# A change to a kernel

A Trainium2 kernel in raw Bass. Each change is traced through the code before it is run; then its result is given, and at the end why.

## The inputs

From the reference program:

~~~python
kernel_name = 'mk_gnn_resnorm_d4_gnn_r8_66ef4c'
~~~

The reference program's inputs, by name, type and shape:

~~~text
x: float32 [6250, 128]
src: int32 [100000]
dst: int32 [100000]
edge_type_32: int32 [100000]
edge_weight: float32 [100000]
L0_gnn_W_lin: float32 [128, 128]
L0_gnn_b_lin: float32 [128]
L0_gnn_W_att: float32 [256, 4]
L0_gnn_b_att: float32 [4]
L1_gnn_W1: float32 [128, 128]
L1_gnn_b1: float32 [128]
L1_gnn_W2: float32 [128, 128]
L1_gnn_b2: float32 [128]
L2_gnn_W_r: float32 [32, 128, 128]
L2_gnn_Wq_w: float32 [128, 128]
L2_gnn_Wq_b: float32 [128]
L2_gnn_Wk_w: float32 [384, 128]
L2_gnn_Wk_b: float32 [128]
L2_gnn_rule_emb: float32 [100, 128]
L2_gnn_bias: float32 [128]
L2_gnn_ln_gamma: float32 [128]
L2_gnn_ln_beta: float32 [128]
L2_gnn_rule_ids: int32 [4]
L3_gnn_W: float32 [128, 128]
L3_gnn_a_src: float32 [128]
L3_gnn_a_dst: float32 [128]
L3_gnn_bias: float32 [128]
~~~

## The kernel

This version passes the check below. Parts that the changes do not touch are left out, as marked.

~~~python
from contextlib import ExitStack
import concourse.bass as bass
from concourse import mybir
P = 128
D = 128
N_NODES = 6250
N_EDGES = 100000
HEADS = 4
TYPES = 32
RULES = 4
NB = 50
NP = P * NB
NREAL = N_NODES // NB
NC = 784
EP = P * NC
EFULL = N_EDGES // NC
EREST = N_EDGES - EFULL * NC
U = 8
STEPS = NC // (2 * U)
PAD_NODE = NP - 1
WIDE = 1024
ROWS = EP // WIDE
RFULL = N_EDGES // WIDE
RREST = N_EDGES - RFULL * WIDE
# ... lines 25 to 27 left out
TALLY = 16
# ... lines 29 to 36 left out
I32 = mybir.dt.int32
AX = mybir.AxisListType.X
class Space:
    def __init__(self, nc, name):
        self.nc, self.name, self.ctx, self.sems = nc, name, ExitStack(), []
# ... lines 42 to 49 left out
    def sb(self, name, shape, dt=F32):
        return self.ctx.enter_context(self.nc.sbuf_tensor(f"{self.name}_{name}", shape, dt))
    def ps(self, name, shape, dt=F32):
        return self.ctx.enter_context(self.nc.psum_tensor(f"{self.name}_{name}", shape, dt))
    def sem(self, name):
        self.sems.append(self.nc.alloc_semaphore(f"{self.name}_{name}"))
        return self.sems[-1]
    def block(self):
        return self.nc.Block()
def rounds(nc, eng, count):
    e = eng.engine
    return nc.Fori(0, count, engines=(e,), head_slot={e: 0})
def hold(eng, sem, value):
    eng.wait_ge(sem, value)
    eng.nop(nofuse=True)
class Chain:
    def __init__(self, eng, sem):
        self.eng, self.sem, self.n, self.step, self.per, self.k = eng, sem, 0, None, 0, 0
    def loop(self, step, per):
        self.step, self.per, self.k = step, per, 0
    def end(self, count):
        assert self.k == self.per, (self.k, self.per)
        self.n += count * self.per
# ... lines 73 to 88 left out
def bc_mid(ap, n):
    return ap.unsqueeze(1).to_broadcast([ap.shape[0], n, ap.shape[1]])
def bc_last(ap, n):
    return ap.unsqueeze(2).to_broadcast([ap.shape[0], ap.shape[1], n])
def bc_last3(ap, n):
    return ap.unsqueeze(3).to_broadcast([ap.shape[0], ap.shape[1], ap.shape[2], n])
def col(ap2, lo, n):
    return ap2[:, bass.ds(lo, n)]
def rounded(dve, chain, out, src, scale, shift):
# ... lines 98 to 107 stand in the diff
        vs, tot, offd = s.sem("vs"), s.sem("tot"), s.sem("offd")
        with s.block() as block:
            @block.vector
            def _(eng):
                v = nc.vector
                chain = Chain(eng, vs)
                v.tensor_tensor_scan(upto[:], g.ones[:, 0:NB], count, 0.0, ALU.mult, ALU.add).then_inc(tot, 1)
                eng.wait_ge(tot, 1)
                eng.wait_ge(offd, 1)
                chain(v.tensor_tensor(upto[:], upto[:], count, ALU.subtract))
# ... lines 118 to 128 left out
def network_steps():
    inner = WIDE.bit_length() - 1
    outer = P.bit_length() - 1
    steps = []
    def straight(block):
        while block > 1:
            steps.append(("straight", block, False))
            block //= 2
    for k in range(1, inner + 1):
        steps.append(("flip", 2 ** k, False))
        straight(2 ** (k - 1))
    for k in range(1, outer + 1):
        steps.append(("across", 0, False))
        steps.append(("flip", 2 ** k, True))
        straight(2 ** (k - 1))
        steps.append(("back", k if k < outer else None, False))
        straight(WIDE)
    return steps
class Network:
    def __init__(self, nc, s, g, keys, pay=None):
        self.nc, self.g, self.keys, self.pay = nc, g, keys, pay
        self.turn = [s.ps(f"turn{q}", [P, 4, P]) for q in range(2)]
        self.ranked, self.turned, self.stood = s.sem("ranked"), s.sem("turned"), s.sem("stood")
        if pay:
            self.pturn = [s.ps(f"pturn{q}", [P, 4, P]) for q in range(2)]
            self.mask = s.sb("mask", [P, 2, WIDE // 2])
            self.masked, self.copied, self.paid = s.sem("masked"), s.sem("copied"), s.sem("paid")
            self.pturned, self.pstood = s.sem("pturned"), s.sem("pstood")
        self.steps = network_steps()
        self.stages = sum(k in ("flip", "straight") for k, _, _ in self.steps)
        self.turns = len(self.steps) - self.stages
        self.result = len(self.steps) % 2
    def on_vector(self, eng, fill):
        v, n, t = self.nc.vector, 0, 0
        for at, (kind, arg, negated) in enumerate(self.steps):
            a, b = self.keys[at % 2], self.keys[1 - at % 2]
            if kind in ("across", "back"):
                fill(t)
                eng.wait_ge(self.turned, 2 * t + 1)
                if kind == "across":
                    v.tensor_copy(b[:, 0:WIDE // 2], self.turn[0][:].rearrange("p u q -> p (u q)")).then_inc(self.stood, 1)
                else:
                    for q in range(2):
                        eng.wait_ge(self.turned, 2 * t + q + 1)
                        c = slice(q * WIDE // 2, (q + 1) * WIDE // 2)
                        flat = self.turn[q][:].rearrange("p u q -> p (u q)")
                        if arg is None:
                            v.tensor_copy(b[:, c], flat).then_inc(self.stood, 1)
                        else:
                            v.tensor_scalar(b[:, c], flat, self.g.signs[:, arg:arg + 1], None, ALU.mult).then_inc(self.stood, 1)
# ... lines 179 to 184 left out
            lo, hi = halves(a, arg, kind == "flip")
            new_lo, new_hi = halves(b, arg, kind == "flip")
            if self.pay:
# ... lines 188 to 190 left out
                if negated:
                    v.scalar_tensor_tensor(mask, hi, -1.0, lo, ALU.mult, ALU.is_lt).then_inc(self.masked, 1)
                else:
                    v.tensor_tensor(mask, hi, lo, ALU.is_lt).then_inc(self.masked, 1)
            if negated:
                v.scalar_tensor_tensor(new_lo, hi, -1.0, lo, ALU.mult, ALU.min).then_inc(self.ranked, 1)
                v.scalar_tensor_tensor(new_hi, hi, -1.0, lo, ALU.mult, ALU.max).then_inc(self.ranked, 1)
            else:
                v.tensor_tensor(new_lo, hi, lo, ALU.min).then_inc(self.ranked, 1)
                v.tensor_tensor(new_hi, hi, lo, ALU.max).then_inc(self.ranked, 1)
            n += 1
            if self.pay:
                w_lo, w_hi = halves(self.pay[at % 2], arg, kind == "flip")
                new_w_lo, new_w_hi = halves(self.pay[1 - at % 2], arg, kind == "flip")
                swap = mask.bitcast(I32)
# ... lines 206 to 209 left out
    def on_tensor(self, pe, fill):
        n, t = 0, 0
        for at, (kind, _, _) in enumerate(self.steps):
            if kind not in ("across", "back"):
                n += 1
                continue
            pe.wait_ge(self.ranked, 2 * n)
            if t:
                pe.wait_ge(self.stood, 2 * t)
            for q in range(2):
                for u in range(4):
                    c = (4 * q + u) * P
                    mm = self.nc.tensor.transpose(self.turn[q][:, u], self.keys[at % 2][:, c:c + P], self.g.ident[:])
                mm.then_inc(self.turned, 1)
            if self.pay:
                pe.wait_ge(self.paid, 2 * n)
                if t:
                    pe.wait_ge(self.pstood, 2 * t)
                for q in range(2):
                    for u in range(4):
                        c = (4 * q + u) * P
                        mm = self.nc.tensor.transpose(self.pturn[q][:, u], self.pay[at % 2][:, c:c + P], self.g.ident[:])
                    mm.then_inc(self.pturned, 1)
            fill(t)
            t += 1
    def on_scalar(self, act):
        n, t = 0, 0
        half = WIDE // 2
        for at, (kind, _, _) in enumerate(self.steps):
            if kind in ("across", "back"):
                if kind == "across":
                    act.wait_ge(self.turned, 2 * t + 2)
                    self.nc.scalar.copy(self.keys[1 - at % 2][:, half:WIDE], self.turn[1][:].rearrange("p u q -> p (u q)")).then_inc(self.stood, 1)
                if self.pay:
                    for q in range(2):
                        act.wait_ge(self.pturned, 2 * t + q + 1)
                        self.nc.scalar.copy(self.pay[1 - at % 2][:, q * half:(q + 1) * half],
                                            self.pturn[q][:].rearrange("p u q -> p (u q)")).then_inc(self.pstood, 1)
                t += 1
            else:
                if self.pay:
                    if n:
                        act.wait_ge(self.paid, 2 * n)
                    if t:
# ... lines 254 to 283 stand in the diff
    def take(self, eng, count):
        eng.wait_ge(self.counted, 1)
        self.nc.vector.tensor_copy(count, self.table[:])
def pack(v, chain, key, top, low, tmp, sign):
    chain(v.tensor_scalar(tmp, top, float(KEY0), None, ALU.add))
# ... lines 289 to 307 stand in the diff
        xT = s.sb("xT", [P, 2, 3, P])
# ... lines 309 to 315 stand in the diff
        tpd, xt, pmd, taken, compact = (s.sem(n) for n in ("tpd", "xt", "pmd", "taken", "compact"))
        kept, fetched, decoded, sjs = s.sem("kept"), s.sem("fetched"), s.sem("decoded"), s.sem("sjs")
        zs = [(g.spread_s, 4), (g.spread_0, 4), (g.spread_3, 4)]
        arrays = (a["src"], a["dst"], a["edge_type_32"], a["edge_weight"])
        with s.block() as block:
            @block.gpsimd
# ... lines 322 to 361 stand in the diff
                v.tensor_scalar(src_s, back[:], -float(KEY0), None, ALU.add)
            @block.tensor
            def _(pe):
                t = nc.tensor
                pe.wait_ge(set_up, 1)
                pe.wait_ge(weights, 16 * 5)
                t.transpose(tp[:, 0], w[:, 0:D], g.ident[:]).then_inc(tpd, 1)
                pe.wait_ge(w_ready, 1)
                t.matmul(tp[:, 1, 0:2 * HEADS], wT[:], att[:].rearrange("p t h -> p (t h)"), start=True, stop=True)
# ... lines 371 to 377 stand in the diff
                    for u, b in enumerate(groups[k]):
                        mm = t.transpose(tp[:, u], g.x[:, b, :], g.ident[:])
                    mm.then_inc(tpd, 1)
                turn(0)
                for k, group in enumerate(groups):
                    if k + 1 < len(groups):
                        turn(k + 1)
                    pe.wait_ge(xt, k + 1)
                    if k >= 2:
                        pe.wait_ge(taken, k - 1)
                    for u, b in enumerate(group):
# ... lines 389 to 398 stand in the diff
                c.copy(w[:, D:W8], tp[:, 1, 0:2 * HEADS]).then_inc(b_ready, 1)
                c.copy(brow[:, D:W8], tp[0:1, 2, 0:2 * HEADS]).then_inc(b_ready, 1)
                def take(k):
                    act.wait_ge(pmd, k + 1)
                    c.copy(rows[:, groups[k][0]:groups[k][-1] + 1, 0:W8], pm[k % 2][:, 0:len(groups[k])]).then_inc(taken, 1)
                for k, group in enumerate(groups):
                    act.wait_ge(tpd, k + 3)
                    if k >= 2:
                        act.wait_ge(pmd, k - 1)
                    c.copy(xT[:, k % 2, 0:len(group)], tp[:, 0:len(group)]).then_inc(xt, 1)
                    if k:
                        take(k - 1)
                take(len(groups) - 1)
                act.wait_ge(taken, len(groups))
                c.copy(sjn, rows[:, :, D + HEADS:W8]).then_inc(compact, 1)
# ... lines 414 to 423 stand in the diff
                sp.dma_start(att[:], a["L0_gnn_W_att"].rearrange("(t k) h -> k t h", t=2)).then_inc(weights, 16)
# ... lines 425 to 438 stand in the diff
                        size = min(U * QROW, NC * n - at)
                        sp.dma_start(flat[:, at:at + size], g.zero[:, 0:size]).then_inc(filled, 16)
                sp.wait_ge(compact, 1)
                sp.dma_start(by_nodes(g.scores0), sjn).then_inc(sjs, 16)
                sp.wait_ge(net.ranked, 2 * net.stages)
                sp.dma_start(g.sorted_a.rearrange("(p j) -> p j", j=WIDE), keys[net.result][0:ROWS, :].bitcast(I32)).then_inc(kept, 16)
# ... lines 445 to 464 stand in the diff
            def _(pool):
                for j in range(NC):
                    nc.gpsimd.indirect_dma_start(out=sj[:, j, :], out_offset=None, in_=g.scores0,
                                                 in_offset=bass.IndirectOffsetOnAxis(ap=at_dst[:, j:j + 1], axis=0)).then_inc(got[j % 2], 16)
                for h in range(2):
                    pool.wait_ge(got[h], 16 * NC // 2)
            @block.vector
# ... lines 472 to 490 stand in the diff
                chain(v.tensor_scalar(part[:], back[:], MID, TYPES - 1, ALU.logical_shift_right, ALU.bitwise_and))
                chain(v.tensor_copy(g.type[:], part[:]))
                chain(v.tensor_scalar(part[:], back[:], HIGH, None, ALU.logical_shift_right))
# ... lines 494 to 508 stand in the diff
                sp.wait_ge(net.ranked, 2 * net.stages)
                sp.dma_start(g.sorted_d.rearrange("(p j) -> p j", j=WIDE), keys[net.result][0:ROWS, :].bitcast(I32)).then_inc(kept, 16)
                sp.wait_ge(net.paid, 2 * net.stages)
                sp.dma_start(g.sorted_w.rearrange("(p j) -> p j", j=WIDE), pay[net.result][0:ROWS, :]).then_inc(kept, 16)
                sp.wait_ge(kept, 16 * 2)
                sp.dma_start(back[:], g.sorted_d.rearrange("(p j) -> p j", j=NC)).then_inc(fetched, 16)
                sp.dma_start(g.weight[:], g.sorted_w.rearrange("(p j) -> p j", j=NC)).then_inc(fetched, 16)
                sp.wait_ge(filled, 16 * (NC // U))
                sp.wait_ge(fetched, 16 * 2)
def mark_segments(nc, name, g, key, keep, keep_back, full, full_back, keep_max=None, keep_back_max=None):
    with Space(nc, name) as s:
        edge = s.sb("edge", [P, 4])
        rows = s.ps("rows", [1, 4, P])
        bc = s.ps("bc", [P, 2, P])
        row = s.sb("row", [1, 4, P])
        nbr = s.ps("nbr", [P, 2])
        mm1, mm2, mm3, vs, a1, a2 = (s.sem(n) for n in ("m1", "m2", "m3", "vs", "a1", "a2"))
        with s.block() as block:
            @block.vector
            def _(eng):
                v = nc.vector
                chain = Chain(eng, vs)
                v.tensor_copy(edge[:, 0:1], key[:, 0:1])
                v.tensor_copy(edge[:, 1:2], key[:, NC - 1:NC]).then_inc(a1, 1)
                v.tensor_tensor(keep[:, 1:NC], key[:, 1:NC], key[:, 0:NC - 1], ALU.is_equal)
                chain(v.tensor_tensor(keep_back[:, 0:NC - 1], key[:, 1:NC], key[:, 0:NC - 1], ALU.is_equal))
                eng.wait_ge(mm1, 1)
                chain(v.memset(row[:], -1.0))
                v.tensor_copy(row[:, 0, 1:P], rows[:, 1, 0:P - 1])
                v.tensor_copy(row[:, 1, 0:P - 1], rows[:, 0, 1:P]).then_inc(a2, 1)
                eng.wait_ge(mm2, 1)
                v.tensor_tensor(keep[:, 0:1], key[:, 0:1], nbr[:, 0:1], ALU.is_equal)
                chain(v.tensor_tensor(keep_back[:, NC - 1:NC], key[:, NC - 1:NC], nbr[:, 1:2], ALU.is_equal))
# ... lines 542 to 547 left out
            def _(pe):
                pe.wait_ge(a1, 1)
                for k in range(2):
                    mm = nc.tensor.matmul(rows[:, k, :], edge[:, k:k + 1], g.ident[:], start=True, stop=True)
                mm.then_inc(mm1, 1)
                pe.wait_ge(a2, 1)
                for k in range(2):
                    mm = nc.tensor.matmul(nbr[:, k:k + 1], row[0:1, k, :], g.ones[0:1, 0:1], start=True, stop=True)
                mm.then_inc(mm2, 1)
                pe.wait_ge(a2, 2)
                for k in range(2):
                    mm = nc.tensor.matmul(bc[:, k, :], edge[:, 2 + k:3 + k].to_broadcast([P, P]), g.ident[:], start=True, stop=True)
                mm.then_inc(mm3, 1)
def segment_scan(nc, name, g, vals, outs, keep, full, op, reverse=False):
# ... lines 562 to 564 left out
    with Space(nc, name) as s:
        last = s.sb("last", [P, W])
        lastT = s.ps("lastT", [W, P])
# ... lines 568 to 570 left out
        back = s.ps("back", [P, W])
        init = s.sb("init", [P, W])
        factor, draft = s.sb("factor", [P, NC]), s.sb("draft", [P, NC])
        vs, a1, m1, a2, m2 = (s.sem(n) for n in ("vs", "a1", "m1", "a2", "m2"))
# ... lines 575 to 577 left out
        with s.block() as block:
            @block.vector
            def _(eng):
                v = nc.vector
                chain = Chain(eng, vs)
# ... lines 583 to 609 left out
def segment_total(nc, name, g, order, vals, outs, op):
    segment_scan(nc, name + "f", g, vals, outs, order.keep[:], order.full, op)
    with Space(nc, name) as s:
        isend = s.sb("isend", [P, NC])
        vs = s.sem("vs")
        with s.block() as block:
            @block.vector
            def _(eng):
                v = nc.vector
                chain = Chain(eng, vs)
# ... lines 620 to 623 left out
def node_ends(nc, name, g, o, count, start, dst_side):
    with Space(nc, name) as s:
# ... lines 626 to 630 left out
        vs, io, made, wrote, got = (s.sem(n) for n in ("vs", "io", "made", "wrote", "got"))
        with s.block() as block:
            @block.gpsimd
            def _(pool):
                nc.gpsimd.iota(nid[:], pattern=[[1, NB]], base=EP, channel_multiplier=NB).then_inc(io, 1)
            @block.vector
            def _(eng):
# ... lines 638 to 644 left out
                eng.wait_ge(io, 1)
# ... lines 646 to 663 left out
class Order:
    def __init__(self, s, name):
        self.keep = s.sb(name + "keep", [P, NC])
        self.keep_back = s.sb(name + "keepb", [P, NC])
        self.full = s.sb(name + "full", [P, P])
        self.full_back = s.sb(name + "fullb", [P, P])
        self.some = s.sb(name + "some", [P, NB])
        self.span = s.sb(name + "span", [P, NB])
        self.end_i = s.sb(name + "endi", [P, NB], I32)
        self.start_i = s.sb(name + "starti", [P, NB], I32)
# ... lines 674 to 683 left out
def spread_scalars(nc, name, g, order, nodes, width, table, first_key, zeros, outs):
    with Space(nc, name) as s:
        wide = s.sb("wide", [P, NC, width])
# ... lines 687 to 689 left out
        with s.block() as block:
# ... lines 691 to 698 left out
            def _(pool):
                for b in range(NB):
                    nc.gpsimd.indirect_dma_start(out=zeros, out_offset=bass.IndirectOffsetOnAxis(ap=order.start_i[:, b:b + 1], axis=0),
                                                 in_=nodes[:, b, :], in_offset=None).then_inc(sent, 16)
# ... lines 703 to 708 left out
            def _(sp):
                sp.dma_start(table.rearrange("(p b) w -> p b w", b=NB), nodes).then_inc(stored, 16)
                sp.wait_ge(sent, 16 * NB)
                sp.dma_start(wide[:], zeros[0:EP, :].rearrange("(p j) w -> p j w", j=NC)).then_inc(ls, 16)
                sp.wait_ge(ls, 16)
                sp.wait_ge(stored, 16)
RING = 4
ACCS = 3
def sum_messages(nc, name, g, order, table, width, index, weigh):
    with Space(nc, name) as s:
        rows = s.sb("rows", [P, RING, U, width])
# ... lines 720 to 774 left out
class Weighed:
    act = None
    def __init__(self, weight):
        self.weight = weight
    def __call__(self, nc, s, us, es, weighed, order, rows, msg):
        self.rows, self.msg, self.v, self.order, self.weighed = rows, msg, nc.vector, order, weighed
# ... lines 781 to 785 left out
    def weigh(self, eng, chain, k, r, m):
        self.v.tensor_tensor(self.msg[:, m], self.rows[:, r, :, 0:D], bc_last(self.weight[:, batch(k)], D), ALU.mult).then_inc(self.weighed, 1)
        eng.wait_ge(self.weighed, k + 1)
class Attended0(Weighed):
    def __init__(self, sj):
        self.sj = sj
# ... lines 792 to 796 left out
    def weigh(self, eng, chain, k, r, m):
        v, a, b, rows = self.v, self.a, self.b, self.rows
        sj = self.sj[:, :, batch(k)].rearrange("p w j -> p j w")
        chain(v.tensor_tensor(a[:, m], rows[:, r, :, D:D + 4], sj, ALU.add))
        chain(v.scalar_tensor_tensor(b[:, m], a[:, m], 0.2, a[:, m], ALU.mult, ALU.max))
        v.tensor_tensor(a[:, m], b[:, m], rows[:, r, :, D + 4:D + 8], ALU.subtract).then_inc(self.us, 1)
# ... lines 803 to 811 left out
class Online3:
    def __init__(self, sd, most, total):
        self.sd, self.most, self.total = sd, most, total
    def __call__(self, nc, s, us, es, weighed, order, rows, msg):
        self.nc, self.us, self.es = nc, us, es
        self.rows, self.msg, self.v, self.order, self.weighed = rows, msg, nc.vector, order, weighed
# ... lines 818 to 832 left out
    def weigh(self, eng, chain, k, r, h):
# ... lines 834 to 844 left out
        v.tensor_tensor(self.msg[:, h], self.rows[:, r, :, 0:D], bc_last(x[:, h, 1], D), ALU.mult).then_inc(self.weighed, 1)
# ... lines 846 to 852 left out
def finish_sum(nc, name, g, order, agg, online=None):
    with Space(nc, name) as s:
# ... lines 855 to 864 left out
        vs, m1, a1, m2, a2, ld, picked, made, us, es = (s.sem(n) for n in ("vs", "m1", "a1", "m2", "a2", "ld", "picked", "made", "us", "es"))
        got = [s.sem(f"got{k}") for k in range(NB // CHUNK)]
        parts = 3 if online else 1
        with s.block() as block:
# ... lines 869 to 878 left out
            def _(pe):
# ... lines 880 to 882 left out
                nc.tensor.transpose(tailT[:], g.tail[:], g.ident[:]).then_inc(m1, 1)
                pe.wait_ge(a1, 1)
                for k in range(parts):
                    mm = nc.tensor.transpose(carryT[:, k], carry[:, k], g.ident[:])
                mm.then_inc(m2, 1)
# ... lines 888 to 897 left out
            def _(eng):
# ... lines 899 to 933 left out
                for b in range(NB):
                    if b >= 4:
                        add(b - 4)
                    v.tensor_scalar(pick[:, b % 4], by_node[:, :, b], g.part[:, 0:1], None, ALU.is_equal).then_inc(picked, 1)
# ... lines 938 to 942 left out
def layernorm(nc, name, y, sq, eps_tile, gamma=None, beta=None, relu=False):
    with Space(nc, name) as s:
        m, r = s.sb("m", [P, NB]), s.sb("r", [P, NB])
        vs, asked, root = s.sem("vs"), s.sem("asked"), s.sem("root")
# ... lines 947 to 974 left out
def node_loop(nc, s, source, stages):
    K = len(stages)
    pe_done, dve_done, vs, feed = s.sem("ped"), s.sem("dved"), s.sem("nvs"), s.sem("feed")
# ... lines 978 to 1006 left out
def load_weights(nc, name, pairs):
    with Space(nc, name) as s:
        ld = s.sem("ld")
        with s.block() as block:
            @block.sync
            def _(sp):
                for dst, src in pairs:
                    sp.dma_start(dst, src).then_inc(ld, 16)
# ... lines 1015 to 1019 left out
def project_and_score(nc, name, g, w, bias_bc, att, n_att, out, scores):
    with Space(nc, name) as s:
# ... lines 1022 to 1028 left out
        def take(chain, b, h):
            if bias_bc is None:
                chain(v.tensor_copy(o[:, h], pm[h][:]))
            else:
                chain(v.tensor_tensor(o[:, h], pm[h][:], bias_bc, ALU.add))
            return v.tensor_copy(xcol(out, b), o[:, h])
# ... lines 1035 to 1044 left out
def layer0(nc, g, O, a, rows, sjn, sj, src_s, count_src, start_src):
    with Space(nc, "l0") as s:
# ... lines 1047 to 1053 left out
        with Space(nc, "l0b") as q:
# ... lines 1055 to 1062 left out
            both = q.sb("both", [P, NC, 8])
            vs, asked, made = q.sem("vs"), q.sem("asked"), q.sem("made")
# ... lines 1065 to 1091 left out
            nodes = q.sb("nodes", [P, NB, 8])
# ... lines 1093 to 1105 left out
        with Space(nc, "l0f") as q:
# ... lines 1107 to 1109 left out
            vs = q.sem("vs")
# ... lines 1111 to 1134 left out
        py = [s.ps(f"py{h}", [P, P]) for h in range(2)]
# ... lines 1136 to 1148 left out
def relation_tables(nc, name, g, a, wr, krv):
    with Space(nc, name) as s:
        wk2, wk3, kb = s.sb("wk2", [P, D]), s.sb("wk3", [P, D]), s.sb("kb", [P, 1])
        ids, rows = s.sb("ids", [RULES, 1], I32), s.sb("rows", [RULES, D])
        hr, rT = s.sb("hr", [P, TYPES]), s.sb("rT", [P, RULES])
        p1, p2, p3 = s.ps("p1", [P, RULES]), s.ps("p2", [P, TYPES]), s.ps("p3", [P, RULES])
        ld, got, vs, m1, a1, m2 = (s.sem(n) for n in ("ld", "got", "vs", "m1", "a1", "m2"))
        with s.block() as block:
# ... lines 1157 to 1180 left out
            def _(pe):
                pe.wait_ge(got, 16)
                nc.tensor.transpose(p1[:], rows[:], g.ident[0:RULES, 0:RULES]).then_inc(m1, 1)
# ... lines 1184 to 1187 left out
def scores_and_projections(nc, name, g, order, base, qv, xT, wr):
    banks, wide = 8, TYPES * D // 8
    assert STEPS == NB - 1
    with Space(nc, name) as s:
# ... lines 1192 to 1202 left out
        vs, fi, fg = s.sem("vs"), s.sem("fi"), s.sem("fg")
# ... lines 1204 to 1206 left out
        with s.block() as block:
            @block.vector
            def _(eng):
# ... lines 1210 to 1212 left out
                for h in range(2):
                    v.tensor_copy(idx[:, h], g.src[:, U * h:U * h + U]).then_inc(idx_ready[h], 1)
                v.tensor_copy(part[:, 0, 0:1], g.dst[:, 0:1]).then_inc(fi, 1)
                eng.wait_ge(fg, 16)
                for i in range(STEPS):
                    chain.loop(i, 2 * (2 * U + 6))
                    for h in range(2):
# ... lines 1220 to 1239 left out
                        v.tensor_copy(idx[:, h], g.src[:, bass.ds(i * 16 + 16 + 8 * h, U)]).then_inc(idx_ready[h], 1)
            @block.tensor
            def _(pe):
                def column():
                    for k in range(banks):
                        nc.tensor.matmul(bank[k][:], fed[:], wr[:, k * wide:(k + 1) * wide], start=True, stop=True).then_inc(multiplied, 1)
# ... lines 1246 to 1251 left out
            def _(act):
                table = g.proj.rearrange("(p b r) f -> p (b r f)", b=NB, r=TYPES)
# ... lines 1254 to 1257 left out
                for i in range(STEPS):
                    for h in range(2):
                        hold(act, stored[h], i * 16 + 16)
                        for k in range(4 * h, 4 * h + 4):
                            hold(act, multiplied, i * 8 + (k + 1))
                            nc.scalar.copy(proj[:, k * wide:(k + 1) * wide], bank[k][:]).then_inc(copied, 1)
# ... lines 1264 to 1267 left out
                for h in range(2):
                    act.wait_ge(stored[h], 16 * NB)
                    for k in range(4 * h, 4 * h + 4):
                        act.wait_ge(multiplied, 8 * (NB - 1) + k + 1)
                        nc.scalar.copy(proj[:, k * wide:(k + 1) * wide], bank[k][:]).then_inc(copied, 1)
                    act.wait_ge(copied, 8 * (NB - 1) + 4 * h + 4)
                    lo = (NB - 1) * TYPES * D + h * part_wide
                    act.dma_start(table[:, lo:lo + part_wide], proj[:, h * part_wide:(h + 1) * part_wide]).then_inc(stored[h], 16)
# ... lines 1276 to 1296 left out
def layer2(nc, g, O, a):
    with Space(nc, "l2") as s:
        ready0 = s.sem("ready0")
        base, qv = s.sb("base", [P, NC]), s.sb("qv", [P, RULES, NC])
# ... lines 1301 to 1303 left out
        with Space(nc, "l2a") as q:
# ... lines 1305 to 1311 left out
            with Space(nc, "l2n") as t_:
# ... lines 1313 to 1322 left out
                def take(c, b, h):
                    v.tensor_copy(xcol(kn, b), qk[h][:, 1])
                    return v.tensor_tensor(qn[:, bass.ds(b, 1), 0:D].rearrange("p o f -> p (o f)"), qk[h][:, 0], bq[:], ALU.add)
# ... lines 1326 to 1348 left out
        with Space(nc, "l2b") as q:
            key, mx = q.sb("key", [P, NC]), q.sb("mx", [P, NC])
# ... lines 1351 to 1362 left out
            vs, asked, made = q.sem("vs"), q.sem("asked"), q.sem("made")
# ... lines 1364 to 1395 left out
    with Space(nc, "l2f") as s:
# ... lines 1397 to 1401 left out
        add_nodes(nc, "l2c", agg[:], bc_mid(bias[:], NB))
        layernorm(nc, "l2d", agg[:], sq[:], g.eps[:], gamma[:], beta[:], relu=True)
        add_nodes(nc, "l2e", g.x[:], agg[:])
        layernorm(nc, "l2g", g.x[:], sq[:], g.eps[:])
def layer3(nc, g, O, a):
    with Space(nc, "l3") as s:
# ... lines 1408 to 1423 left out
        with Space(nc, "l3b") as q:
            sd = q.sb("sd", [P, NC])
            both = q.sb("both", [P, NC, 4])
            spread_scalars(nc, "l3d", g, O.dst, sn[:], 4, g.scores0, g.dst[:, 0:1], g.spread_3, [None, sd[:]])
# ... lines 1428 to 1431 left out
            sum_messages(nc, "l3z", g, O.dst, g.table3, D + 4, g.src, Online3(sd, both, both))
# ... lines 1433 to 1437 left out
            gather_at_nodes(nc, "l3h", g.stats4, O.dst.end_i, stat, 4)
        agg = s.sb("agg", [P, NB, D])
        carried = s.sb("carried", [P, NB, D + 2])
        finish_sum(nc, "l3y", g, O.dst, agg, online=(ends[:, 0:1], ends[:, 1:2], carried))
# ... lines 1442 to 1444 left out
        vs, asked, made = s.sem("vs"), s.sem("asked"), s.sem("made")
        with s.block() as block:
            @block.vector
            def _(eng):
                v = nc.vector
                chain = Chain(eng, vs)
# ... lines 1451 to 1456 left out
                known(fe[:], stat[:, :, 0], O.dst.some[:])
                known(fc[:], carried[:, :, D + 1], O.dst.span[:])
# ... lines 1459 to 1477 left out
                chain(v.tensor_tensor(agg[:], agg[:], bc_mid(bias[:], NB), ALU.add))
# ... lines 1479 to 1486 left out
        layernorm(nc, "l3n", g.x[:], agg[:], g.eps[:])
class Shared:
    pass
def kernel_body(nc, a, out, layers=4):
    with Space(nc, "g") as s:
# ... lines 1492 to 1494 left out
        g.sorted_a, g.sorted_d, g.sorted_w = dram("sorted_a", (EP,), I32), dram("sorted_d", (EP,), I32), dram("sorted_w", (EP,))
# ... lines 1496 to 1503 left out
        g.zmat, g.ones, g.iota, g.ident, g.after = (s.sb(n, [P, P]) for n in ("zmat", "ones", "iota", "ident", "after"))
        g.part, g.eps, g.tail, g.signs = s.sb("part", [P, 1]), s.sb("eps", [P, 1]), s.sb("tail", [P, D]), s.sb("signs", [P, 8])
        g.src, g.dst = s.sb("src", [P, NC + 16]), s.sb("dst", [P, NC + 16])
        g.type, g.weight = s.sb("type", [P, NC]), s.sb("weight", [P, NC])
        O.dst = Order(s, "do")
        with Space(nc, "first") as f:
            rows, sjn, sj = f.sb("rows", [P, NB, ROW0]), f.sb("sjn", [P, NB, HEADS]), f.sb("sj", [P, NC, HEADS])
            src_s, count_src, start_src = f.sb("srcs", [P, NC]), f.sb("csrc", [P, NB]), f.sb("ssrc", [P, NB])
            with Space(nc, "prep") as q:
                g.zero, g.steps = q.sb("zero", [P, U * QROW]), q.sb("steps", [P, P, TALLY], BF16)
                count_dst, start_dst = q.sb("cdst", [P, NB]), q.sb("sdst", [P, NB])
# ... lines 1515 to 1522 stand in the diff
                node_ends(nc, "de", g, O.dst, count_dst[:], start_dst[:], True)
            layer0(nc, g, O, a, rows, sjn, sj, src_s, count_src, start_src)
        for layer in (layer1, layer2, layer3):
            layer(nc, g, O, a)
        store_rows(nc, "out", [(out.rearrange("(p b) f -> p b f", b=NB), g.x[0:NREAL, :, :])])
_INS = ['x', 'src', 'dst', 'edge_type_32', 'edge_weight', 'L0_gnn_W_lin', 'L0_gnn_b_lin', 'L0_gnn_W_att', 'L0_gnn_b_att',
        'L1_gnn_W1', 'L1_gnn_b1', 'L1_gnn_W2', 'L1_gnn_b2', 'L2_gnn_W_r', 'L2_gnn_Wq_w', 'L2_gnn_Wq_b', 'L2_gnn_Wk_w',
# ... lines 1530 to 1532 left out
def kernel(**inputs):
# ... lines 1534 to 1538 left out
    arrays, args = {}, {}
    for name in _INS:
        arr = _np.ascontiguousarray(inputs[name])
        arrays[f"in_{name}_dram"] = arr
        args[name] = nc.dram_tensor(f"in_{name}_dram", arr.shape, _mybir.dt.from_np(arr.dtype), kind="ExternalInput").ap()
    out = nc.dram_tensor("out_0_dram", (N_NODES, D), F32, kind="ExternalOutput").ap()
    kernel_body(nc, args, out, LAYERS)
    r = _run(nc, [arrays], core_ids=[0])
    return r.results[0]["out_0_dram"]
~~~

## The check

Each version is built for the chip and then run in the instruction-level simulator with its race detector on. The run must end, and the outputs must be finite and agree with the reference within bounds. A version can fail by a data race, a semaphore race, a deadlock, NaN or inf, wrong values, a read of memory that it has not written, or a refusal by the build. The simulator fills memory that was never written with NaN and refuses most reads of bytes that still belong to an earlier tile.

## Change 1, to the kernel above

~~~diff
--- before.py
+++ after.py
@@ -98,10 +98,6 @@
     chain(dve.tensor_scalar(out, src, scale, shift, ALU.mult, ALU.add))
     chain(dve.tensor_scalar(out, out, MAGIC, None, ALU.add))
     chain(dve.tensor_scalar(out, out, MAGIC, None, ALU.subtract))
-def digits(nc, s, chain, key, hi, lo):
-    v = nc.vector
-    rounded(v, chain, hi, key, 1.0 / NB, -(NB - 1) / 2.0 / NB)
-    chain(v.scalar_tensor_tensor(lo, hi, -float(NB), key, ALU.mult, ALU.add))
 def first_positions(nc, name, g, count, start):
     with Space(nc, name) as s:
         off, upto = s.ps("off", [P, 1]), s.sb("upto", [P, NB])
@@ -254,30 +250,40 @@
                         act.wait_ge(self.pstood, 2 * t)
                     self.nc.scalar.copy(self.pay[1 - at % 2][:], self.pay[at % 2][:]).then_inc(self.copied, 1)
                 n += 1
+RING2 = 2
 class Tally:
-    def __init__(self, nc, s, g, hi, lo, turns):
-        self.nc, self.g, self.hi, self.lo, self.turns = nc, g, hi, lo, turns
-        self.oh, self.ol = s.sb("oh", [P, 4, P, TALLY], BF16), s.sb("ol", [P, 4, NB, TALLY], BF16)
-        self.table = s.ps("tally", [P, NB])
-        self.offered, self.tallied, self.counted = s.sem("offered"), s.sem("tallied"), s.sem("counted")
+    def __init__(self, nc, s, g, name, raw, loaded, turns):
+        self.nc, self.g, self.raw, self.loaded, self.turns = nc, g, raw, loaded, turns
+        self.hi, self.lo = s.sb(name + "hib", [P, NC], BF16), s.sb(name + "lob", [P, NC], BF16)
+        self.oh, self.ol = s.sb(name + "oh", [P, RING2, P, TALLY], BF16), s.sb(name + "ol", [P, RING2, NB, TALLY], BF16)
+        self.table = s.ps(name + "tally", [P, NB])
+        self.offered, self.tallied, self.counted = s.sem(name + "offered"), s.sem(name + "tallied"), s.sem(name + "counted")
         self.batches = NC // TALLY
+    def digits(self, eng, chain, key, hi, lo):
+        v = self.nc.vector
+        eng.wait_ge(*self.loaded)
+        chain(v.tensor_copy(key, self.raw))
+        rounded(v, chain, hi, key, 1.0 / NB, -(NB - 1) / 2.0 / NB)
+        chain(v.scalar_tensor_tensor(lo, hi, -float(NB), key, ALU.mult, ALU.add))
+        v.tensor_copy(self.hi[:], hi)
+        chain(v.tensor_copy(self.lo[:], lo))
     def share(self, t):
         return range(t * self.batches // self.turns, (t + 1) * self.batches // self.turns)
     def offer(self, eng, t):
         v = self.nc.vector
         for c in self.share(t):
-            if c >= 4:
-                eng.wait_ge(self.tallied, c - 3)
+            if c >= RING2:
+                eng.wait_ge(self.tallied, c - RING2 + 1)
             cols = slice(c * TALLY, (c + 1) * TALLY)
-            v.tensor_tensor(self.oh[:, c % 4], self.g.steps[:], bc_mid(self.hi[:, cols], P), ALU.is_equal)
-            v.tensor_tensor(self.ol[:, c % 4], self.g.steps[:, 0:NB], bc_mid(self.lo[:, cols], NB), ALU.is_equal).then_inc(self.offered, 1)
+            v.tensor_tensor(self.oh[:, c % RING2], self.g.steps[:], bc_mid(self.hi[:, cols], P), ALU.is_equal)
+            v.tensor_tensor(self.ol[:, c % RING2], self.g.steps[:, 0:NB], bc_mid(self.lo[:, cols], NB), ALU.is_equal).then_inc(self.offered, 1)
     def count(self, pe, t):
         if t == 0:
             self.nc.tensor.matmul(self.table[:], self.g.zmat[:], self.g.zmat[:, 0:NB], start=True, stop=False)
         for c in self.share(t):
             pe.wait_ge(self.offered, c + 1)
             for u in range(TALLY):
-                mm = self.nc.tensor.matmul(self.table[:], self.oh[:, c % 4, :, u], self.ol[:, c % 4, :, u], start=False, stop=False)
+                mm = self.nc.tensor.matmul(self.table[:], self.oh[:, c % RING2, :, u], self.ol[:, c % RING2, :, u], start=False, stop=False)
             mm.then_inc(self.tallied, 1)
         if t == self.turns - 1:
             self.nc.tensor.matmul(self.table[:], self.g.zmat[:], self.g.zmat[:, 0:NB], start=False, stop=True).then_inc(self.counted, 1)
@@ -289,19 +295,15 @@
     chain(v.tensor_scalar(tmp, tmp, HIGH, None, ALU.logical_shift_left))
     chain(v.tensor_tensor(key.bitcast(I32), tmp, low, ALU.bitwise_or))
     chain(v.tensor_scalar(key, key, sign, None, ALU.mult))
-def sort_by_source(nc, g, a, wide, keys, rows, sjn, count, src_s, at_dst):
+def sort_by_source(nc, g, a, wide, keys, rows, sjn, raw, src_s, at_dst):
     W8 = D + 2 * HEADS
     groups = [list(range(b, min(b + 3, NB))) for b in range(0, NB, 3)]
     with Space(nc, "sa") as s:
-        raw = s.sb("raw", [P, 2, NC], I32)
         rest = s.sb("rest", [1, WIDE], I32)
         ipart, irow = s.sb("ipart", [P, 1], I32), s.sb("irow", [P, P], I32)
         isteps = s.sb("isteps", [P, P, TALLY], I32)
         tmp = s.sb("tmp", [P, WIDE], I32)
         bits = s.sb("bits", [P, 8], I32)
-        fkey = s.sb("fkey", [P, NC])
-        hi, lo = s.sb("hi", [P, NC]), s.sb("lo", [P, NC])
-        hib, lob = s.sb("hib", [P, NC], BF16), s.sb("lob", [P, NC], BF16)
         back = s.sb("back", [P, NC], I32)
         w, wT = s.sb("w", [P, W8]), s.sb("wT", [P, D])
         att, brow, bcol, battr = s.sb("att", [P, 2, HEADS]), s.sb("brow", [1, W8]), s.sb("bcol", [P, 1]), s.sb("battr", [1, 2 * HEADS])
@@ -309,7 +311,7 @@
         tp = s.ps("tp", [P, 4, P])
         pm = [s.ps(f"pm{h}", [P, 3, W8]) for h in range(2)]
         net = Network(nc, s, g, keys)
-        tally = Tally(nc, s, g, hib, lob, net.turns)
+        cleared, nodes_a = s.sem("cleared"), s.sem("nodesa")
         ready, io, vs, filled = s.sem("ready"), s.sem("io"), s.sem("vs"), s.sem("filled")
         edges, plain, nodes, weights, other, padded = (s.sem(n) for n in ("edges", "plain", "nodes", "weights", "other", "padded"))
         set_up, w_ready, b_ready, scored = s.sem("setup"), s.sem("wready"), s.sem("bready"), s.sem("scored")
@@ -322,40 +324,37 @@
             def _(pool):
                 nc.gpsimd.iota(ipart[:], pattern=[[0, 1]], base=0, channel_multiplier=1).then_inc(io, 1)
                 nc.gpsimd.iota(irow[:], pattern=[[1, P]], base=0, channel_multiplier=0).then_inc(io, 1)
+                nc.gpsimd.memset(g.x[96:P], 0.0).then_inc(cleared, 1)
                 nc.gpsimd.iota(isteps[:], pattern=[[1, P], [0, TALLY]], base=0, channel_multiplier=0).then_inc(io, 1)
             @block.vector
             def _(eng):
                 v = nc.vector
                 chain = Chain(eng, vs)
                 v.memset(wide[96:P, 0:2, :], ABOVE)
+                v.memset(rest[:], PAD_NODE).then_inc(ready, 1)
                 v.memset(wide[96:P, 2:4, :], 0)
-                v.memset(rest[:], PAD_NODE)
                 v.memset(raw[96:P], PAD_NODE).then_inc(ready, 1)
-                v.memset(g.zero[:], 0.0)
-                v.memset(g.x[96:P], 0.0).then_inc(ready, 1)
                 v.memset(battr[:], 0.0).then_inc(ready, 1)
-                v.memset(g.zmat[:], 0.0)
-                v.memset(g.eps[:], 1e-5)
                 v.memset(g.ones[:], 1.0)
-                eng.wait_ge(io, 3)
+                eng.wait_ge(io, 2)
                 chain(v.tensor_copy(g.part[:], ipart[:]))
                 chain(v.tensor_copy(g.iota[:], irow[:]))
                 v.tensor_scalar(g.ident[:], g.iota[:], g.part[:, 0:1], None, ALU.is_equal)
                 v.tensor_scalar(g.after[:], g.iota[:], g.part[:, 0:1], None, ALU.is_gt).then_inc(set_up, 1)
-                v.tensor_copy(g.steps[:], isteps[:])
                 for k in range(7):
                     chain(v.tensor_scalar(bits[:, k:k + 1], ipart[:], k, 1, ALU.logical_shift_right, ALU.bitwise_and))
                 chain(v.tensor_scalar(g.signs[:, 0:7], bits[:, 0:7], -2.0, 1.0, ALU.mult, ALU.add))
-                eng.wait_ge(edges, 16 * 4)
+                eng.wait_ge(edges, 16 * 6)
                 eng.wait_ge(padded, 16 * 2)
                 pack(v, chain, keys[0][:], wide[:, 0, :], wide[:, 1, :], tmp[:], g.signs[:, 0:1])
-                eng.wait_ge(plain, 16 * 2)
-                chain(v.tensor_copy(fkey[:], raw[:, 0]))
-                digits(nc, s, chain, fkey[:], hi[:], lo[:])
-                v.tensor_copy(hib[:], hi[:])
-                chain(v.tensor_copy(lob[:], lo[:]))
-                net.on_vector(eng, lambda t: tally.offer(eng, t))
-                tally.take(eng, count)
+                def later(t):
+                    if t == 0:
+                        v.memset(g.zero[:], 0.0).then_inc(ready, 1)
+                        v.memset(g.zmat[:], 0.0)
+                        v.memset(g.eps[:], 1e-5)
+                        eng.wait_ge(io, 3)
+                        v.tensor_copy(g.steps[:], isteps[:])
+                net.on_vector(eng, later)
                 eng.wait_ge(fetched, 16)
                 chain(v.tensor_scalar(at_dst, back[:], (1 << MID) - 1, None, ALU.bitwise_and))
                 chain(v.tensor_scalar(back[:], back[:], HIGH, None, ALU.logical_shift_right))
@@ -371,7 +370,7 @@
                 t.matmul(tp[0:1, 2, 0:2 * HEADS], bcol[:], att[:].rearrange("p t h -> p (t h)"), start=True, stop=False)
                 t.matmul(tp[0:1, 2, 0:2 * HEADS], g.ones[0:1, 0:1], battr[:], start=False, stop=True).then_inc(tpd, 1)
                 pe.wait_ge(b_ready, 2)
-                pe.wait_ge(nodes, 16)
+                pe.wait_ge(nodes, 16 * 3)
                 def turn(k):
                     if k:
                         pe.wait_ge(xt, k)
@@ -389,10 +388,15 @@
                         t.matmul(pm[k % 2][:, u], xT[:, k % 2, u], w[:], start=True, stop=False)
                         mm = t.matmul(pm[k % 2][:, u], g.ones[0:1, :], brow[:], start=False, stop=True)
                     mm.then_inc(pmd, 1)
-                net.on_tensor(pe, lambda t_: tally.count(pe, t_))
+                net.on_tensor(pe, lambda t_: None)
             @block.scalar
             def _(act):
                 c = nc.scalar
+                flat = a["x"].rearrange("(p b) f -> p b f", b=NB)
+                act.dma_start(g.x[0:96], flat[0:96]).then_inc(nodes, 16)
+                act.wait_ge(cleared, 1)
+                act.dma_start(g.x[96:112], flat[96:112]).then_inc(nodes, 16)
+                act.dma_start(g.x[112:NREAL], flat[112:NREAL]).then_inc(nodes, 16)
                 act.wait_ge(tpd, 1)
                 c.copy(wT[:], tp[:, 0]).then_inc(w_ready, 1)
                 act.wait_ge(tpd, 2)
@@ -414,10 +418,14 @@
                 net.on_scalar(act)
             @block.sync
             def _(sp):
+                load = [arr[0:RFULL * WIDE].rearrange("(p j) -> p j", j=WIDE) for arr in arrays]
+                tail = [arr[RFULL * WIDE:N_EDGES].rearrange("(p j) -> p j", p=1) for arr in arrays]
+                for k in range(2):
+                    sp.dma_start(wide[0:96, k, :], load[k][0:96]).then_inc(edges, 16)
                 sp.wait_ge(ready, 1)
                 for k in range(2):
-                    sp.dma_start(wide[0:RFULL, k, :], arrays[k][0:RFULL * WIDE].rearrange("(p j) -> p j", j=WIDE)).then_inc(edges, 16)
-                    sp.dma_start(wide[RFULL:RFULL + 1, k, 0:RREST], arrays[k][RFULL * WIDE:N_EDGES].rearrange("(p j) -> p j", p=1)).then_inc(edges, 16)
+                    sp.dma_start(wide[96:RFULL, k, :], load[k][96:RFULL]).then_inc(edges, 16)
+                    sp.dma_start(wide[RFULL:RFULL + 1, k, 0:RREST], tail[k]).then_inc(edges, 16)
                     sp.dma_start(wide[RFULL:RFULL + 1, k, RREST:WIDE], rest[:, RREST:WIDE]).then_inc(padded, 16)
                 sp.wait_ge(ready, 3)
                 sp.dma_start(w[:, 0:D], a["L0_gnn_W_lin"]).then_inc(weights, 16)
@@ -425,14 +433,17 @@
                 sp.dma_start(brow[:, 0:D], a["L0_gnn_b_lin"].rearrange("(o n) -> o n", o=1)).then_inc(weights, 16)
                 sp.dma_start(bcol[:], a["L0_gnn_b_lin"].rearrange("(k o) -> k o", o=1)).then_inc(weights, 16)
                 sp.dma_start(battr[:, 0:HEADS], a["L0_gnn_b_att"].rearrange("(o n) -> o n", o=1)).then_inc(weights, 16)
-                sp.dma_start(g.x[0:NREAL, :, :], a["x"].rearrange("(p b) f -> p b f", b=NB)).then_inc(nodes, 16)
-                sp.dma_start(raw[0:EFULL, 0, :], arrays[0][0:EFULL * NC].rearrange("(p j) -> p j", j=NC)).then_inc(plain, 16)
-                sp.dma_start(raw[EFULL:EFULL + 1, 0, 0:EREST], arrays[0][EFULL * NC:N_EDGES].rearrange("(p j) -> p j", p=1)).then_inc(plain, 16)
+                for k in range(2):
+                    by_row = arrays[k][0:EFULL * NC].rearrange("(p j) -> p j", j=NC)
+                    for lo, hi in ((0, 112), (112, EFULL)):
+                        sp.dma_start(raw[lo:hi, k, :], by_row[lo:hi]).then_inc(plain, 16)
+                    sp.dma_start(raw[EFULL:EFULL + 1, k, 0:EREST], arrays[k][EFULL * NC:N_EDGES].rearrange("(p j) -> p j", p=1)).then_inc(plain, 16)
                 for k in range(2, 4):
                     out = (lambda ap: ap.bitcast(F32)) if k == 3 else (lambda ap: ap)
-                    sp.dma_start(out(wide[0:RFULL, k, :]), arrays[k][0:RFULL * WIDE].rearrange("(p j) -> p j", j=WIDE)).then_inc(other, 16)
-                    sp.dma_start(out(wide[RFULL:RFULL + 1, k, 0:RREST]),
-                                 arrays[k][RFULL * WIDE:N_EDGES].rearrange("(p j) -> p j", p=1)).then_inc(other, 16)
+                    sp.dma_start(out(wide[0:96, k, :]), load[k][0:96]).then_inc(other, 16)
+                    sp.dma_start(out(wide[96:RFULL, k, :]), load[k][96:RFULL]).then_inc(other, 16)
+                    sp.dma_start(out(wide[RFULL:RFULL + 1, k, 0:RREST]), tail[k]).then_inc(other, 16)
+                sp.wait_ge(ready, 4)
                 for buf, n in zs:
                     flat = buf[0:EP, :].rearrange("(p j) w -> p (j w)", j=NC)
                     for at in range(0, NC * n, U * QROW):
@@ -445,20 +456,19 @@
                 sp.wait_ge(kept, 16)
                 sp.dma_start(back[:], g.sorted_a.rearrange("(p j) -> p j", j=NC)).then_inc(fetched, 16)
                 sp.wait_ge(sjs, 16)
-                sp.wait_ge(other, 16 * 4)
+                sp.wait_ge(other, 16 * 6)
+                sp.wait_ge(plain, 16 * 6)
                 sp.wait_ge(filled, 16 * 3 * (-(-NC * 4 // (U * QROW))))
-def sort_by_target(nc, g, a, wide, keys, pay, count, at_dst, sj):
+def sort_by_target(nc, g, a, wide, keys, pay, raw, count_src, count_dst, at_dst, sj):
     with Space(nc, "sd") as s:
         tmp = s.sb("tmp", [P, WIDE], I32)
-        raw = s.sb("raw", [P, NC], I32)
         fkey = s.sb("fkey", [P, NC])
         hi, lo = s.sb("hi", [P, NC]), s.sb("lo", [P, NC])
-        hib, lob = s.sb("hib", [P, NC], BF16), s.sb("lob", [P, NC], BF16)
         back = s.sb("back", [P, NC], I32)
         part = s.sb("part", [P, NC], I32)
         net = Network(nc, s, g, keys, pay)
-        tally = Tally(nc, s, g, hib, lob, net.turns)
-        vs, ready, plain, kept, fetched, filled = (s.sem(n) for n in ("vs", "ready", "plain", "kept", "fetched", "filled"))
+        vs, ready, kept, fetched, filled = (s.sem(n) for n in ("vs", "ready", "kept", "fetched", "filled"))
+        tallies = [Tally(nc, s, g, n, raw[:, k], (ready, 1), net.turns) for k, n in enumerate(("s", "t"))]
         got = [s.sem(f"got{h}") for h in range(2)]
         with s.block() as block:
             @block.gpsimd
@@ -472,19 +482,19 @@
             def _(eng):
                 v = nc.vector
                 chain = Chain(eng, vs)
-                v.memset(raw[96:P], PAD_NODE).then_inc(ready, 1)
-                v.memset(g.src[:, NC:], 0.0)
+                v.memset(g.src[:, NC:], 0.0).then_inc(ready, 1)
                 v.memset(g.dst[:, NC:], 0.0)
                 chain(v.tensor_scalar(tmp[:], wide[:, 2, :], MID, None, ALU.logical_shift_left))
                 chain(v.tensor_tensor(wide[:, 0, :], wide[:, 0, :], tmp[:], ALU.bitwise_or))
                 pack(v, chain, keys[0][:], wide[:, 1, :], wide[:, 0, :], tmp[:], g.signs[:, 0:1])
-                eng.wait_ge(plain, 16 * 2)
-                chain(v.tensor_copy(fkey[:], raw[:]))
-                digits(nc, s, chain, fkey[:], hi[:], lo[:])
-                v.tensor_copy(hib[:], hi[:])
-                chain(v.tensor_copy(lob[:], lo[:]))
-                net.on_vector(eng, lambda t: tally.offer(eng, t))
-                tally.take(eng, count)
+                for tally in tallies:
+                    tally.digits(eng, chain, fkey[:], hi[:], lo[:])
+                def offer(t):
+                    for tally in tallies:
+                        tally.offer(eng, t)
+                net.on_vector(eng, offer)
+                tallies[0].take(eng, count_src)
+                tallies[1].take(eng, count_dst)
                 eng.wait_ge(fetched, 16 * 2)
                 chain(v.tensor_scalar(part[:], back[:], (1 << MID) - 1, None, ALU.bitwise_and))
                 chain(v.tensor_copy(g.src[:, 0:NC], part[:]))
@@ -494,15 +504,15 @@
                 v.tensor_scalar(g.dst[:, 0:NC], part[:], -float(KEY0), None, ALU.add)
             @block.tensor
             def _(pe):
-                net.on_tensor(pe, lambda t: tally.count(pe, t))
+                def count(t):
+                    for tally in tallies:
+                        tally.count(pe, t)
+                net.on_tensor(pe, count)
             @block.scalar
             def _(act):
                 net.on_scalar(act)
             @block.sync
             def _(sp):
-                sp.wait_ge(ready, 1)
-                sp.dma_start(raw[0:EFULL, :], a["dst"][0:EFULL * NC].rearrange("(p j) -> p j", j=NC)).then_inc(plain, 16)
-                sp.dma_start(raw[EFULL:EFULL + 1, 0:EREST], a["dst"][EFULL * NC:N_EDGES].rearrange("(p j) -> p j", p=1)).then_inc(plain, 16)
                 flat = g.spread_q[0:EP, :].rearrange("(p j) w -> p (j w)", j=NC)
                 for i in range(NC // U):
                     sp.dma_start(flat[:, i * U * QROW:(i + 1) * U * QROW], g.zero[:]).then_inc(filled, 16)
@@ -1515,8 +1525,9 @@
                 wide, at_dst = q.sb("wide", [P, 4, WIDE], I32), q.sb("atdst", [P, NC], I32)
                 keys = [q.sb(f"key{h}", [P, WIDE]) for h in range(2)]
                 pay = [wide[:, 3, :].bitcast(F32), q.sb("pay1", [P, WIDE])]
-                sort_by_source(nc, g, a, wide, keys, rows, sjn[:], count_src[:], src_s[:], at_dst[:])
-                sort_by_target(nc, g, a, wide, keys, pay, count_dst[:], at_dst, sj)
+                raw = q.sb("raw", [P, 2, NC], I32)
+                sort_by_source(nc, g, a, wide, keys, rows, sjn[:], raw, src_s[:], at_dst[:])
+                sort_by_target(nc, g, a, wide, keys, pay, raw, count_src[:], count_dst[:], at_dst, sj)
                 first_positions(nc, "fs", g, count_src[:], start_src[:])
                 first_positions(nc, "fd", g, count_dst[:], start_dst[:])
                 mark_segments(nc, "dm", g, g.dst, O.dst.keep, O.dst.keep_back, O.dst.full, O.dst.full_back)
~~~

### Trace

1. The hunks in order.
- The free function `digits` is removed.
- `Tally` now owns bf16 `hi` and `lo`. Its `oh`/`ol` ring shrinks from 4 to `RING2 = 2`, names get a prefix, and a `digits` method waits on `loaded`.
- `sort_by_source` loses its local `raw`, `fkey`, `hi`, `lo` and the tally, and gains `cleared` and `nodes_a`.
- Pool: a memset of `g.x[96:P]` increments `cleared`.
- Vector: the memsets and `ready` increments are reordered, `io` is waited at 2 and `edges` at 96. The `zero`, `zmat`, `eps` and `steps` writes move into `later(0)`.
- Tensor: `nodes` is waited at 48, and the fill is empty.
- Scalar: three DMAs into `g.x` on `nodes`.
- Sync: the `wide` loads split at partition 96, both `raw` planes load here, and `ready` 4, `other` 96 and `plain` 96 are new waits.
- `sort_by_target`: two tallies on `raw[:, k]` with `loaded = (ready, 1)`. The `plain` semaphore and its loads are gone.
- `kernel_body`: `raw` moves into `prep`.

2. `ready` in `sort_by_source`. The vector increments come in this order: the `rest` memset gives 1, `raw[96:P]` gives 2, `battr` gives 3, and `g.zero` inside `later(0)` gives 4. All four come from one engine, and the Trainium skill page "PSUM — Partial Sum Buffer" states the VectorE queue is strict FIFO. Each wait value therefore names one instruction.
- The first DMAs write `wide[0:96, k]`, k = 0, 1, with no wait. The memset writes `wide[96:P, 0:2]`, so the partitions are disjoint.
- `sp.wait_ge(ready, 1)` precedes `wide[96:97]` (RFULL = 100000 // 1024 = 97), the tail at partition 97 and the read of `rest`. The `wide[96:P, 0:2]` memset is ahead of the `rest` memset, so it is covered.
- `sp.wait_ge(ready, 3)` precedes the `battr` load, the `raw` loads and `wide[..., 2:4]`. The memsets of all three are at or before increment 3.
- `sp.wait_ge(ready, 4)` precedes the fills that read `g.zero`.

3. DMA counts.
- `edges`: 2 + 2×2 = 6 DMAs, waited at 96.
- `padded`: 2, waited at 32.
- `plain`: per k, (0,112), (112,127) and the tail, giving 6. EFULL = 100000 // 784 = 127 and EREST = 432.
- `other`: 3×2 = 6.
- `nodes`: 3, waited at 48.

Every wait is the full total, so no partial count can meet it. Is `raw` fully written? Partitions 0..126 are loaded whole. Partition 127 has columns 0:432 loaded and the remainder comes from `memset(raw[96:P], PAD_NODE)`, for both planes.

4. Can moving `ready` 4 into the network hang? `later(0)` runs at the first "across" step, after the 55 in-row stages (1+2+…+10), and `fill(t)` comes before `eng.wait_ge(self.turned, 1)`. Those stages need only `edges`, `padded` and `io`. With no `pay` they involve no other engine, and sync issues those DMAs before it blocks on `ready` 4. `eng.wait_ge(io, 3)` is met by pool, which waits on nothing. The weights are issued before `ready` 4, so tensor and scalar proceed and reach `compact`. The chain has no cycle.

5. `io` and pool. The order is ipart (1), irow (2), the memset on `cleared`, isteps (3). Wait 2 covers `ipart` and `irow`, and wait 3 covers `isteps`. The memset writes 32 SBUF partitions starting at 96, which pool may touch, and it shares no bytes with its iota neighbours. `act.wait_ge(cleared, 1)` precedes the DMAs to `g.x[96:112]` and `[112:125]`, while `g.x[0:96]` lies outside the memset. Tensor reads partitions 125..127 of `g.x`, written only by pool. The order runs memset → `cleared` → scalar's DMAs → `nodes` 48 → tensor.

6. Late constants. `g.zmat` and `g.steps` had the tally as their printed reader in this block, and it is gone. The next printed readers are in `sort_by_target`, and `g.eps` is read in later layers. `g.ones` is still written before the `set_up` increment, which tensor waits on first. The `steps` copy sits among key operations on other buffers. `Space`'s exit, lines 42 to 49, is left out. The printed code already passes `at_dst` and `g.ident` across this boundary with no semaphore of their own. For `raw`, sync waits `plain` 96 before its block ends, so the DMAs have landed inside the first block.

7. The removed `tally.take` and `eng.wait_ge(plain, 32)` on vector. `count_src` is now written in `sort_by_target`, and its first printed reader is `first_positions`, called afterwards. `fkey`, `hi` and `lo` have no remaining use in `sort_by_source`, where `lo, hi` survive only as loop integers.

8. `digits` twice on shared `fkey`, `hi`, `lo`. `ready` reaches 1 from vector's own first memset, so the wait is met both times. First pass: copy, three `rounded` steps and the `lo` step are chained. Then come `v.tensor_copy(self.hi[:], hi)` unchained and `chain(v.tensor_copy(self.lo[:], lo))`. Does the second pass overwrite `hi` under the unchained read? A chained copy follows that read on the FIFO queue, and a chained `fkey` write stands between them and the `hi` write. The body of `Chain.__call__` is left out. Values: hi ≤ 6399/50 → 127 and lo ≤ 49, both exact in bf16.

9. The ring of 2. There are 49 batches and 14 turns (7 across, 7 back). share(0) = 0..2, share(1) = 3..6, share(13) = 45..48.
- t = 0, vector: s0, s1, then s2 waits `stallied` ≥ 1 and reuses slot 0.
- Tensor must first issue the turn-0 transposes. They need `ranked` ≥ 110 and `paid` ≥ 110, which come from stages before `fill(0)`. It then counts s0 on `soffered` ≥ 1, releasing s2. Tally t follows in the same order on both engines.
- t = 1: tensor needs `stood` ≥ 2 and `pstood` ≥ 2, which come from the turn-0 copies that vector issues after `fill(0)` and from scalar. Batch 3 waits `tallied` ≥ 2, long met. Batch 5 (slot 1) waits 4, meaning batch 3, the last slot-1 reader, is done. Batch 3 is counted in `count(1)`, after transposes that need nothing from `fill(1)`.
- Last: batch 48 (slot 0) waits 47, which batch 46 supplies.

Slot reuse is ordered and nothing circles.

10. PSUM in `sort_by_target`. `turn` takes 2 banks and `pturn` 2 banks, at 4×128×4 = 2048 bytes each. The two tables take 200 bytes each. Could two open groups share a bank? The skill warns that a second `first_mm` clears the bits of the whole bank. If the tables shared one, `start=True` for t would come after s0..s2 and erase the partial counts, and `take` of s could collide with tensor's last writes to t. The allocator is not printed. Banks are free: four full ones plus one per table makes six of eight. The tables are separate tensors, and no printed line places them together. Each `take` waits its own `counted`.

11. SBUF. The rings cost 2 × (8192 + 3200) = 22784 bytes, equal to the old 16384 + 6400. Net growth is 3136 for `raw` and 3136 for the extra bf16 pair. The total cannot be formed.

12. Weighing. Counts match, every moved write has a wait ahead of its reader, and no cycle was found. The riskiest new access is the pool-cleared `g.x[96:P]` overwritten by scalar's DMAs, closed by `act.wait_ge(cleared, 1)`. The remaining doubts are the placement of the two tables and SBUF headroom. A pass is expected.

Verdict before the run: it passes the check (chance of passing: 72 in 100).

### Result

The version failed with a data race.

~~~text
RaceCondition: Serialization hazard (Pool instruction with Q7 core 6 writing SBUF partitions 96-111 then Pool instruction with Q7 core 0 writing SBUF partitions 96-111): the earlier instruction is Pool instruction #7 and engine Pool is only synchronized with Pool instructions through #4 when the current instruction issues; two Q7 cores both reading, or both writing, the same 16 SBUF partitions at the same time can corrupt data and hang the Pool engine (seen on trn2 hardware). Make the Pool engine wait for the earlier instruction's completion before it issues the current one.
Earlier instruction:
I-53 :  PL Iota out=[dt.int32@sa_irow_set:[[128, 128], [1, 128]]] pattern=[[1, 128]] base=0 channel_multiplier=0  update:S[sa_io]++1
Current instruction:
I-54 :  PL Memset out=[dt.float32@g_x_set+614400:[[6400, 32], [1, 6400]]] mode=Const constant=0  update:S[sa_cleared]++1
~~~

## Trying a fix

The message names the `irow` iota (I-53, Pool #7) and the `g.x` memset (I-54), with Pool synchronized only through #4. Q7 cores are counted from the operand's start partition. `irow` starts at partition 0, so core 6 writes partitions 96-111. `g.x[96:P]` starts at 96, so core 0 writes those same partitions. Disjoint bytes, on which step 5 relied, do not remove this hazard, and consecutive Pool instructions are no barrier between cores. The added memset line set it off. The pair is mirrored behind it: the `isteps` iota starts at 0 again, so its core 6 meets the memset's core 0. If the memset stays on Pool between the two iotas, a repair must supply a completion wait or an explicit drain on each side. Waits on `io` and `cleared` keep the memset on Pool and ahead of the long iota.

~~~diff
--- before.py
+++ after.py
@@ -325,5 +325,7 @@
                 nc.gpsimd.iota(ipart[:], pattern=[[0, 1]], base=0, channel_multiplier=1).then_inc(io, 1)
                 nc.gpsimd.iota(irow[:], pattern=[[1, P]], base=0, channel_multiplier=0).then_inc(io, 1)
+                pool.wait_ge(io, 2)
                 nc.gpsimd.memset(g.x[96:P], 0.0).then_inc(cleared, 1)
+                pool.wait_ge(cleared, 1)
                 nc.gpsimd.iota(isteps[:], pattern=[[1, P], [0, TALLY]], base=0, channel_multiplier=0).then_inc(io, 1)
             @block.vector
~~~

`io` reaches 2 only when both earlier iotas are complete, and `cleared` reaches 1 only when the memset is. Both changes of start partition are then ordered. The third `io` increment comes after the new wait, so it cannot disturb it, and vector's waits at 2 and 3 keep their meaning. Pool waits only on its own earlier work, so no cycle arises, and no space is added. What remains is a later fault that this one hid, such as the two tally tables sharing a PSUM bank. Chance of passing: 84 in 100.

The patched version passed the check.

The run confirms that the two Pool waits clear the reported hazard, with no later fault showing in the check; the patched version was not run on a chip. The patch cures the fault. Neither wait was tested alone, so the need for `pool.wait_ge(cleared, 1)` rests on the rule. The patch gives up the overlap of the memset with its neighbouring iotas. Issued last in this block, the memset would by the rule need only one wait there, on `io` at 3; that order was not run.

## Why change 1 failed

The deciding rule comes from the message: two Q7 cores must not both write, or both read, the same 16 partitions at once, here even in different tensors. The Trainium skill page "GPSIMD Engine Reference" agrees that consecutive Pool instructions are no barrier.

In the kernel before the change the three iotas all started at partition 0, so each group of 16 kept one core, and this memset ran on vector.

The message reports corruption and hangs seen on trn2.

The trace in hindsight. Step 5 stopped short at "shares no bytes with its iota neighbours", which is true but not enough: it never asked which core serves which partitions. The printed Pool block showed the signs: four instructions with no `pool.wait_ge`, the new one starting at partition 96 between two that span all 128.

Step 12 named the right instruction as riskiest but closed it with `act.wait_ge(cleared, 1)`, which orders scalar's DMAs after the memset and does nothing for Pool's own neighbours. Its claim that "every moved write has a wait ahead of its reader" tested only readers.

The counts in steps 3, 4 and 9 recount correctly. The two tally tables doubted in step 10 stand unchanged in the patched version, which passed the check.

To carry over. For Pool compute instructions, count the Q7 cores from each operand's start partition. Where two instructions both read, or both write, the same 16 partitions through different cores, check that Pool waits for the earlier one's completion before it issues the later one, even if the tensors are disjoint or other instructions stand between them.
